# Deeper PSUM rotation and software-pipelined h·W stages in the last two graph-convolution layers

A Trainium2 kernel in raw Bass, reviewed for correctness before it was run.

## The reference

~~~python
import numpy as np
import jax
import jax.numpy as jnp
def _softmax(x, axis=-1):
    return jax.nn.softmax(x, axis=axis)
def _gelu(x):
    return jax.nn.gelu(x, approximate=True)
def _silu(x):
    return jax.nn.silu(x)
def _sigmoid(x):
    return jax.nn.sigmoid(x)
def _layernorm(x, axis=-1, eps=1e-05):
    m = jnp.mean(x, axis=axis, keepdims=True)
    v = jnp.var(x, axis=axis, keepdims=True)
    return (x - m) / jnp.sqrt(v + eps)
def _scatter_add(tgt, idx, src, axis=0):
    return tgt.at[idx].add(src)
def _segment_sum(src, seg, n):
    return jax.ops.segment_sum(src, seg, n)
kernel_name = 'mk_gnn_preln_d4_gnn_r32_41b06c'
def setup_inputs(seed: int=0):
    np.random.seed(seed)
    _w = jnp.asarray
    def _rec_inputs():
        import jax
        import jax.numpy as jnp
        _gk = jax.random.key(seed)
        x = -0.0001006 + 1 * jax.random.normal(jax.random.fold_in(_gk, 1), (3125, 96), jnp.float32)
        _s = jax.random.randint(jax.random.fold_in(_gk, 2), (50000,), 0, 3125, jnp.int32)
        _d = jax.random.randint(jax.random.fold_in(_gk, 3), (50000,), 0, 3125, jnp.int32)
        _loop = jnp.arange(3125, dtype=jnp.int32)
        src = jnp.concatenate([_s, _d, _loop])
        dst = jnp.concatenate([_d, _s, _loop])
        _o = jnp.argsort(dst, stable=True)
        src = src[_o]
        dst = dst[_o]
        edge_attr_64 = 0.000189758 + 1.00013 * jax.random.normal(jax.random.fold_in(_gk, 11), (103125, 64), jnp.float32)
        edge_weight = jax.random.uniform(jax.random.fold_in(_gk, 13), (103125,), jnp.float32, 0.0, 0.999998)
        return (x, src, dst, edge_attr_64, edge_weight)
    x, src, dst, edge_attr_64, edge_weight = _rec_inputs()
    def _L0_gnn_setup():
        import jax, jax.numpy as jnp
        import numpy as np
        K = 10
        ALPHA = 0.1
        BETA = 0.9
        N_NODES = 50000
        N_EDGES = 25000
        D_FEAT = 96
        key = jax.random.key(seed)
        k1, k2, k3 = jax.random.split(key, 3)
        x = jax.random.normal(k1, (N_NODES, D_FEAT), dtype=jnp.float32)
        row = jax.random.randint(k2, (N_EDGES,), 0, N_NODES, dtype=jnp.int64)
        col = jax.random.randint(k3, (N_EDGES,), 0, N_NODES, dtype=jnp.int64)
        edge_index = jnp.stack([row, col], axis=0)
        return {'x': x, 'edge_index': edge_index}
    _L0_gnn_all = _L0_gnn_setup()
    _L0_gnn_in = {k: v for k, v in _L0_gnn_all.items() if k in ()}
    del _L0_gnn_all
    def _L1_gnn_setup():
        import jax, jax.numpy as jnp
        import numpy as np
        N, E = (50000, 25000)
        NODE_DIM, EDGE_DIM = (96, 64)
        IN_DIM = 2 * NODE_DIM + EDGE_DIM
        key = jax.random.key(seed)
        k = jax.random.split(key, 7)
        h = jax.random.normal(k[0], (N, NODE_DIM), dtype=jnp.float32)
        edge_index = jax.random.randint(k[1], (2, E), 0, N, dtype=jnp.int64)
        edge_attr = jax.random.normal(k[2], (E, EDGE_DIM), dtype=jnp.float32)
        s = 1.0 / np.sqrt(IN_DIM)
        W_e = jax.random.uniform(k[3], (IN_DIM, NODE_DIM), jnp.float32, -s, s)
        b_e = jax.random.uniform(k[4], (NODE_DIM,), jnp.float32, -s, s)
        W_n = jax.random.uniform(k[5], (IN_DIM, NODE_DIM), jnp.float32, -s, s)
        b_n = jax.random.uniform(k[6], (NODE_DIM,), jnp.float32, -s, s)
        return {'h': h, 'edge_index': edge_index, 'edge_attr': edge_attr, 'W_e': W_e, 'b_e': b_e, 'W_n': W_n, 'b_n': b_n}
    _L1_gnn_all = _L1_gnn_setup()
    _L1_gnn_in = {k: v for k, v in _L1_gnn_all.items() if k in ('W_e', 'b_e', 'W_n', 'b_n')}
    del _L1_gnn_all
    def _L2_gnn_setup():
        import jax, jax.numpy as jnp
        import numpy as np
        EPS = 1e-05
        def _gcn_conv(x, edge_index, W, b):
            h = x @ W
            src, dst = (edge_index[0], edge_index[1])
            msgs = h[src]
            agg = jax.ops.segment_sum(msgs, dst, num_segments=x.shape[0])
            return agg + b
        def _graph_norm(x, weight, bias, mean_scale):
            mean = jnp.mean(x, axis=0, keepdims=True)
            xc = x - mean_scale * mean
            var = jnp.mean(xc * xc, axis=0, keepdims=True)
            return xc * jax.lax.rsqrt(var + EPS) * weight + bias
        key = jax.random.key(seed)
        ks = jax.random.split(key, 8)
        N, E, D = (50000, 25000, 96)
        x = jax.random.normal(ks[0], (N, D), dtype=jnp.float32)
        edge_index = jax.random.randint(ks[1], (2, E), 0, N, dtype=jnp.int32)
        s = 1.0 / np.sqrt(D)
        W1 = jax.random.normal(ks[2], (D, D), dtype=jnp.float32) * s
        b1 = jnp.zeros((D,), dtype=jnp.float32)
        W2 = jax.random.normal(ks[3], (D, D), dtype=jnp.float32) * s
        b2 = jnp.zeros((D,), dtype=jnp.float32)
        gn1_w = jnp.ones((D,), dtype=jnp.float32)
        gn1_b = jnp.zeros((D,), dtype=jnp.float32)
        gn1_a = jnp.ones((D,), dtype=jnp.float32)
        gn2_w = jnp.ones((D,), dtype=jnp.float32)
        gn2_b = jnp.zeros((D,), dtype=jnp.float32)
        gn2_a = jnp.ones((D,), dtype=jnp.float32)
        return {'x': x, 'edge_index': edge_index, 'W1': W1, 'b1': b1, 'W2': W2, 'b2': b2, 'gn1_w': gn1_w, 'gn1_b': gn1_b, 'gn1_a': gn1_a, 'gn2_w': gn2_w, 'gn2_b': gn2_b, 'gn2_a': gn2_a}
    _L2_gnn_all = _L2_gnn_setup()
    _L2_gnn_in = {k: v for k, v in _L2_gnn_all.items() if k in ('W1', 'b1', 'W2', 'b2', 'gn1_w', 'gn1_b', 'gn1_a', 'gn2_w', 'gn2_b', 'gn2_a')}
    del _L2_gnn_all
    def _L3_gnn_setup():
        import jax, jax.numpy as jnp
        import numpy as np
        N_NODES = 50000
        N_EDGES = 25000
        FEAT = 96
        def gcn_conv(x, edge_index, edge_weight, W, b, n_nodes):
            row, col = (edge_index[0], edge_index[1])
            loop = jnp.arange(n_nodes, dtype=edge_index.dtype)
            row = jnp.concatenate([row, loop])
            col = jnp.concatenate([col, loop])
            ew = jnp.concatenate([edge_weight, jnp.ones((n_nodes,), x.dtype)])
            deg = jax.ops.segment_sum(ew, col, num_segments=n_nodes)
            dinv = jnp.where(deg > 0, jax.lax.rsqrt(deg), jnp.zeros_like(deg))
            norm = dinv[row] * ew * dinv[col]
            h = x @ W
            msg = h[row] * norm[:, None]
            out = jax.ops.segment_sum(msg, col, num_segments=n_nodes)
            return out + b
        key = jax.random.key(seed)
        k = jax.random.split(key, 6)
        x = jax.random.normal(k[0], (N_NODES, FEAT), dtype=jnp.float32)
        edge_index = jax.random.randint(k[1], (2, N_EDGES), 0, N_NODES, dtype=jnp.int64)
        edge_weight = jax.random.uniform(k[2], (N_EDGES,), dtype=jnp.float32)
        s = 1.0 / np.sqrt(FEAT)
        W1 = jax.random.normal(k[3], (FEAT, FEAT), dtype=jnp.float32) * s
        W2 = jax.random.normal(k[4], (FEAT, FEAT), dtype=jnp.float32) * s
        b1 = jnp.zeros((FEAT,), dtype=jnp.float32)
        b2 = jnp.zeros((FEAT,), dtype=jnp.float32)
        return {'x': x, 'edge_index': edge_index, 'edge_weight': edge_weight, 'W1': W1, 'b1': b1, 'W2': W2, 'b2': b2}
    _L3_gnn_all = _L3_gnn_setup()
    _L3_gnn_in = {k: v for k, v in _L3_gnn_all.items() if k in ('W1', 'b1', 'W2', 'b2')}
    del _L3_gnn_all
    return {'x': x, 'src': src, 'dst': dst, 'edge_attr_64': edge_attr_64, 'edge_weight': edge_weight, 'L1_gnn_W_e': _L1_gnn_in['W_e'], 'L1_gnn_b_e': _L1_gnn_in['b_e'], 'L1_gnn_W_n': _L1_gnn_in['W_n'], 'L1_gnn_b_n': _L1_gnn_in['b_n'], 'L2_gnn_W1': _L2_gnn_in['W1'], 'L2_gnn_b1': _L2_gnn_in['b1'], 'L2_gnn_W2': _L2_gnn_in['W2'], 'L2_gnn_b2': _L2_gnn_in['b2'], 'L2_gnn_gn1_w': _L2_gnn_in['gn1_w'], 'L2_gnn_gn1_b': _L2_gnn_in['gn1_b'], 'L2_gnn_gn1_a': _L2_gnn_in['gn1_a'], 'L2_gnn_gn2_w': _L2_gnn_in['gn2_w'], 'L2_gnn_gn2_b': _L2_gnn_in['gn2_b'], 'L2_gnn_gn2_a': _L2_gnn_in['gn2_a'], 'L3_gnn_W1': _L3_gnn_in['W1'], 'L3_gnn_b1': _L3_gnn_in['b1'], 'L3_gnn_W2': _L3_gnn_in['W2'], 'L3_gnn_b2': _L3_gnn_in['b2']}
def reference(x, src, dst, edge_attr_64, edge_weight, L1_gnn_W_e, L1_gnn_b_e, L1_gnn_W_n, L1_gnn_b_n, L2_gnn_W1, L2_gnn_b1, L2_gnn_W2, L2_gnn_b2, L2_gnn_gn1_w, L2_gnn_gn1_b, L2_gnn_gn1_a, L2_gnn_gn2_w, L2_gnn_gn2_b, L2_gnn_gn2_a, L3_gnn_W1, L3_gnn_b1, L3_gnn_W2, L3_gnn_b2):
    import jax
    import jax.numpy as jnp
    def _L0_gnn_ref(x, edge_index):
        import jax, jax.numpy as jnp
        import numpy as np
        K = 10
        ALPHA = 0.1
        BETA = 0.9
        N_NODES = 50000
        N_EDGES = 25000
        D_FEAT = 96
        n = x.shape[0]
        row, col = (edge_index[0], edge_index[1])
        ones = jnp.ones((edge_index.shape[1],), dtype=x.dtype)
        deg_row = jnp.maximum(jax.ops.segment_sum(ones, row, num_segments=n), 1.0)
        deg_col = jnp.maximum(jax.ops.segment_sum(ones, col, num_segments=n), 1.0)
        w = jax.lax.rsqrt(deg_row[row] * deg_col[col])
        def spmm(feat):
            msg = feat[col] * w[:, None]
            return jax.ops.segment_sum(msg, row, num_segments=n)
        h = x
        out = h
        for _ in range(K):
            out = spmm(out) * BETA + h * ALPHA
        theta = BETA ** K + ALPHA * sum((BETA ** i for i in range(K)))
        return out / jnp.asarray(theta, dtype=x.dtype)
    def _L1_gnn_ref(h, edge_index, edge_attr, W_e, b_e, W_n, b_n):
        import jax, jax.numpy as jnp
        import numpy as np
        N, E = (50000, 25000)
        NODE_DIM, EDGE_DIM = (96, 64)
        IN_DIM = 2 * NODE_DIM + EDGE_DIM
        src, dst = (edge_index[0], edge_index[1])
        concat = jnp.concatenate([h[src], h[dst], edge_attr], axis=-1)
        gates = jax.nn.sigmoid(concat @ W_e + b_e)
        messages = jax.nn.softplus(concat @ W_n + b_n)
        gated = gates * messages
        n = h.shape[0]
        h_new = jax.ops.segment_sum(gated, dst, num_segments=n)
        edge_count = jax.ops.segment_sum(jnp.ones((dst.shape[0],), h.dtype), dst, num_segments=n)
        edge_count = jnp.clip(edge_count, 1.0, None)[:, None]
        return h + h_new / edge_count
    def _L2_gnn_ref(x, edge_index, W1, b1, W2, b2, gn1_w, gn1_b, gn1_a, gn2_w, gn2_b, gn2_a):
        import jax, jax.numpy as jnp
        import numpy as np
        EPS = 1e-05
        def _gcn_conv(x, edge_index, W, b):
            h = x @ W
            src, dst = (edge_index[0], edge_index[1])
            msgs = h[src]
            agg = jax.ops.segment_sum(msgs, dst, num_segments=x.shape[0])
            return agg + b
        def _graph_norm(x, weight, bias, mean_scale):
            mean = jnp.mean(x, axis=0, keepdims=True)
            xc = x - mean_scale * mean
            var = jnp.mean(xc * xc, axis=0, keepdims=True)
            return xc * jax.lax.rsqrt(var + EPS) * weight + bias
        identity = x
        h = _gcn_conv(x, edge_index, W1, b1)
        h = _graph_norm(h, gn1_w, gn1_b, gn1_a)
        h = jax.nn.relu(h)
        h = h + identity
        identity = h
        h2 = _gcn_conv(h, edge_index, W2, b2)
        h2 = _graph_norm(h2, gn2_w, gn2_b, gn2_a)
        h2 = jax.nn.relu(h2)
        h2 = h2 + identity
        return h2
    def _L3_gnn_ref(x, edge_index, edge_weight, W1, b1, W2, b2):
        import jax, jax.numpy as jnp
        import numpy as np
        N_NODES = 50000
        N_EDGES = 25000
        FEAT = 96
        def gcn_conv(x, edge_index, edge_weight, W, b, n_nodes):
            row, col = (edge_index[0], edge_index[1])
            loop = jnp.arange(n_nodes, dtype=edge_index.dtype)
            row = jnp.concatenate([row, loop])
            col = jnp.concatenate([col, loop])
            ew = jnp.concatenate([edge_weight, jnp.ones((n_nodes,), x.dtype)])
            deg = jax.ops.segment_sum(ew, col, num_segments=n_nodes)
            dinv = jnp.where(deg > 0, jax.lax.rsqrt(deg), jnp.zeros_like(deg))
            norm = dinv[row] * ew * dinv[col]
            h = x @ W
            msg = h[row] * norm[:, None]
            out = jax.ops.segment_sum(msg, col, num_segments=n_nodes)
            return out + b
        n = x.shape[0]
        h = gcn_conv(x, edge_index, edge_weight, W1, b1, n)
        h = jax.nn.relu(h)
        h = gcn_conv(h, edge_index, edge_weight, W2, b2, n)
        return jax.nn.log_softmax(h, axis=1)
    edge_index = jnp.stack([src, dst])
    h = jnp.maximum(_layernorm(x, axis=-1), 0.0)
    x = x + _L0_gnn_ref(h, edge_index)
    h = jnp.maximum(_layernorm(x, axis=-1), 0.0)
    x = x + _L1_gnn_ref(h, edge_index, edge_attr_64, L1_gnn_W_e, L1_gnn_b_e, L1_gnn_W_n, L1_gnn_b_n)
    h = jnp.maximum(_layernorm(x, axis=-1), 0.0)
    x = x + _L2_gnn_ref(h, edge_index, L2_gnn_W1, L2_gnn_b1, L2_gnn_W2, L2_gnn_b2, L2_gnn_gn1_w, L2_gnn_gn1_b, L2_gnn_gn1_a, L2_gnn_gn2_w, L2_gnn_gn2_b, L2_gnn_gn2_a)
    h = jnp.maximum(_layernorm(x, axis=-1), 0.0)
    x = x + _L3_gnn_ref(h, edge_index, edge_weight, L3_gnn_W1, L3_gnn_b1, L3_gnn_W2, L3_gnn_b2)
    return x
_drawn_inputs = setup_inputs
def setup_inputs(seed=0):
    import zlib
    import numpy as np
    out = dict(_drawn_inputs(seed))
    spreads = {'L2_gnn_b1': (0.0, 0.8),
     'L2_gnn_b2': (0.0, 0.8),
     'L2_gnn_gn1_w': (1.0, 0.2),
     'L2_gnn_gn1_b': (0.0, 0.33),
     'L2_gnn_gn1_a': (1.0, 0.2),
     'L2_gnn_gn2_w': (1.0, 0.2),
     'L2_gnn_gn2_b': (0.0, 0.339),
     'L2_gnn_gn2_a': (1.0, 0.2),
     'L3_gnn_b1': (0.0, 0.43),
     'L3_gnn_b2': (0.0, 0.271)}
    factors = {'edge_attr_64': 8.0, 'edge_weight': 8.0, 'L1_gnn_b_e': 8.0, 'L1_gnn_b_n': 8.0}
    for name, (base, spread) in spreads.items():
        noise = np.random.default_rng([zlib.crc32(name.encode()), seed]).standard_normal(out[name].shape)
        drawn = base * np.exp(spread * noise) if base else spread * noise
        out[name] = jnp.asarray(drawn.astype(out[name].dtype))
    for name, factor in factors.items():
        out[name] = (out[name] * factor).astype(out[name].dtype)
    return out
~~~

## The kernel before

This version passed the check below.

Parts that the change does not touch are left out, as marked.

~~~python
from contextlib import ExitStack
import concourse.bass as bass
from concourse import mybir
F32, F16, BF16 = mybir.dt.float32, mybir.dt.float16, mybir.dt.bfloat16
I32, I16 = mybir.dt.int32, mybir.dt.int16
ALU = mybir.AluOpType
ACT = mybir.ActivationFunctionType
AX = mybir.AxisListType
P = 128
N, D, E, DE = 3125, 96, 103125, 64
NT = -(-N // P)
NP = NT * P
LAST = N - (NT - 1) * P
ET = 896
EG = ET // P
WIN = 8
NW = NP // WIN
WPT = P // WIN
WC = WIN * NT
CH = 4
SE = 6
NO_NODE = 4000
QG = 5
TCLAMP = -(-E // P)
ETC = TCLAMP + 16
ETB = TCLAMP + CH
K_STEPS, ALPHA, BETA = 10, 0.1, 0.9
THETA = BETA ** K_STEPS + ALPHA * sum(BETA ** i for i in range(K_STEPS))
LN_EPS = 1e-5
USCALE = 64.0
RING = 5
EVAC0 = 7
LOSCALE = 2048.0
class Scope:
    def __init__(self, nc, ctx, stage):
        self.nc, self.ctx, self.stage = nc, ctx, stage
    def sb(self, name, shape, dt):
        return self.ctx.enter_context(self.nc.sbuf_tensor(f"{self.stage}_{name}", shape, dt))
    def ps(self, name, shape, dt=F32):
        return self.ctx.enter_context(self.nc.psum_tensor(f"{self.stage}_{name}", shape, dt))
    def sem(self, name):
        return self.ctx.enter_context(self.nc.semaphore(f"{self.stage}_{name}"))
# ... lines 43 to 166 left out
def build_matrices(nc, tab_d, key, smod, wpart, CT, indeg, C_d, W_d):
    with ExitStack() as ctx:
# ... lines 169 to 172 left out
        wbase = m.sb("wbase", [P, NW], F32)
        ident = m.sb("ident16", [P, P], F16)
        kw = m.sb("kw", [P, 3, CH], F16)
        M = m.sb("M", [P, 3, WC, CH], BF16)
        S = m.sb("S", [P, 3, 4, P, CH], BF16)
        Cblk = m.sb("Cblk", [P, NT, P], F16)
        Wblk = m.sb("Wblk", [P, NT, P], F32)
        rowh = Cblk[:, 0, :]
        win = m.ps("win", [P, 4, 512])
        tp = m.ps("tp", [P, 4, 8, P], F16)
        s_const = m.sem("constants_made")
        s_tab = m.sem("table_loaded")
# ... lines 185 to 192 left out
        s_xused = m.sem("more_operands_used")
        s_tp = m.sem("tile_transposed")
        s_ct = m.sem("transposed_out")
        s_cst = m.sem("C_stored")
# ... lines 197 to 229 left out
        def _(dve):
            dve.wait_ge(s_const, NT + 3)
            nc.vector.tensor_tensor(ident[:, :], rowh, colsS[:, :, 0], ALU.is_equal).then_inc(s_const, 1)
            dve.wait_ge(s_tab, 16)
            def operands(slot, w, t, keys, hots, made, n):
                nc.vector.tensor_scalar(kw[:, slot, :], key[:, bass.ds(t, CH)], wbase[:, bass.ds(w, 1)], 1000.0,
                                        ALU.subtract, ALU.min).then_inc(keys, 1)
                nc.vector.tensor_tensor(S[:, slot, 0, :, :], colsS[:, :, :],
                                        smod[:, bass.ds(t, CH)].unsqueeze(1).to_broadcast([P, P, CH]),
# ... lines 239 to 265 left out
        def _(pe):
# ... lines 267 to 286 left out
            with pe.Fori(0, NT) as j:
# ... lines 288 to 304 left out
                for g in range(5):
                    if g == 4:
                        pe.wait_ge(s_ct, j * 5 + 5)
                    for k in range(5):
                        mm = pe.transpose(tp[:, g % 4, k, :], Cblk[:, 5 * g + k, :], ident[:, :])
                    mm.then_inc(s_tp, 1)
        @block.scalar
        def _(act):
            act.preload_act_table(ACT.Copy)
            with act.Fori(0, NT) as j:
                act.wait_ge(s_cst, j * 16 + 1)
                act.wait_ge(s_wst, j * 16 + 1)
                with act.Fori(0, WPT // 4) as q:
                    w0 = j * WPT + q * 4
                    for b in range(4):
                        at = q * (4 * WIN) + b * WIN
                        act.wait_ge(s_built, w0 + b + 3)
                        nc.scalar.activation(Cblk[:, :, bass.ds(at, WIN)],
                                             win[:, b, 0:WC].rearrange("p (k d) -> p k d", d=WIN),
                                             ACT.Copy, scale=0.5).then_inc(s_evac, 1)
                        nc.scalar.activation(Wblk[:, :, bass.ds(at, WIN)],
                                             win[:, b, WC:2 * WC].rearrange("p (k d) -> p k d", d=WIN),
                                             ACT.Copy).then_inc(s_evac, 1)
                for g in range(5):
                    act.wait_ge(s_tp, j * 5 + g + 1)
                    nc.scalar.activation(CT[:, bass.ds(j, 1), g * 5 * P:(g + 1) * 5 * P],
                                         tp[:, g % 4, 0:5, :].rearrange("p k d -> p (k d)").unsqueeze(1), ACT.Copy,
                                         accum_out=indeg[:, bass.ds(j * 5 + g, 1)]).then_inc(s_ct, 1)
def layernorm_relu(nc, do, act_do, x, out, stat, scratch, eps=LN_EPS):
    mean, var, rstd = stat[:, 0, :], stat[:, 1, :], stat[:, 2, :]
    do(nc.vector.tensor_reduce(mean, x, AX.X, ALU.add))
    do(nc.vector.tensor_scalar(mean, mean, 1.0 / D, None, ALU.mult))
    do(nc.vector.tensor_tensor(out, x, mean.unsqueeze(2).to_broadcast([P, NT, D]), ALU.subtract))
    do(nc.vector.tensor_tensor(scratch, out, out, ALU.mult))
    do(nc.vector.tensor_reduce(var, scratch, AX.X, ALU.add))
# ... lines 340 to 343 left out
def propagate(nc, x_in, CT, indeg, x_out_d):
    with ExitStack() as ctx:
# ... lines 346 to 349 left out
        U = m.sb("U", [P, 2, NT, 2, D], F16)
# ... lines 351 to 357 left out
        lo, s, v, d = (h[:, i * RING:(i + 1) * RING, :] for i in range(4))
        acc = m.ps("acc", [P, RING, 512])
        deg = m.ps("deg", [P, 512])
        s_x = m.sem("x_loaded")
        s_one = m.sem("one_made")
# ... lines 363 to 383 left out
        def _(dve):
# ... lines 385 to 399 left out
            do(nc.vector.reciprocal(dr[:, :], dr[:, :]))
            do(nc.vector.tensor_scalar(gd[:, :], dc[:, :], ALPHA * USCALE, None, ALU.mult))
            do(nc.vector.scalar_tensor_tensor(a[:, :], dr[:, :], 2.0 * BETA, dc[:, :], ALU.mult, ALU.mult))
            do(nc.vector.tensor_scalar(c[:, :], dr[:, :], 2.0 * BETA / USCALE / THETA, None, ALU.mult))
            do(nc.vector.tensor_tensor(g[:, :, :], h[:, :, :], gd[:, :].unsqueeze(2).to_broadcast([P, NT, D]), ALU.mult))
            do(nc.vector.scalar_tensor_tensor(x[:, :, :], h[:, :, :], ALPHA / THETA, x[:, :, :], ALU.mult, ALU.add))
            do(nc.vector.tensor_scalar(h[:, :, :], g[:, :, :], 1.0 / ALPHA, None, ALU.mult))
            do(nc.vector.tensor_copy(U[:, 0, :, 0, :], h[:, :, :]))
            do(nc.vector.tensor_tensor(h[:, :, :], h[:, :, :], U[:, 0, :, 0, :], ALU.subtract))
            do(nc.vector.tensor_scalar(U[:, 0, :, 1, :], h[:, :, :], LOSCALE, None, ALU.mult))
            dve.sem_inc(s_u, NT)
            def step(nxt, at, n):
                for k in range(NT):
                    dve.wait_ge(s_lo, n + k + 1 + RING)
                    nc.vector.tensor_tensor(s[:, k % RING, :], lo[:, k % RING, :], acc[:, k % RING, 0:D], ALU.add).then_inc(s_s, 1)
                    dve.wait_ge(s_s, n + k + 1 + RING)
                    if nxt is None:
                        nc.vector.scalar_tensor_tensor(x[:, k, :], s[:, k % RING, :], c[:, k:k + 1], x[:, k, :],
                                                       ALU.mult, ALU.add).then_inc(s_fin, 1)
# ... lines 419 to 421 left out
                    dve.wait_ge(s_hi, n + k + 1)
                    nc.vector.tensor_tensor(d[:, k % RING, :], v[:, k % RING, :], U[:, nxt, k, 0, :], ALU.subtract).then_inc(s_d, 1)
            with dve.Fori(0, K_STEPS - 2, 2) as i:
                for b in range(2):
                    step(1 - b, b, i * NT + b * NT)
            step(1, 0, (K_STEPS - 2) * NT)
            step(None, 1, (K_STEPS - 1) * NT)
        @block.scalar
        def _(act):
# ... lines 431 to 435 left out
            def step(nxt, n):
                for k in range(NT + 1):
                    if k < NT:
                        act.wait_ge(s_acc, n + k + 1)
                        nc.scalar.activation(lo[:, k % RING, :], acc[:, k % RING, D:2 * D], ACT.Copy,
                                             scale=1.0 / LOSCALE).then_inc(s_lo, 1)
                        if nxt is not None:
                            act.wait_ge(s_new, n + k + 1)
                            nc.scalar.activation(U[:, nxt, k, 0, :], v[:, k % RING, :], ACT.Copy).then_inc(s_hi, 1)
                    if k >= 1 and nxt is not None:
                        act.wait_ge(s_d, n + k)
                        nc.scalar.activation(U[:, nxt, k - 1, 1, :], d[:, (k - 1) % RING, :], ACT.Copy,
                                             scale=LOSCALE).then_inc(s_u, 1)
            with act.Fori(0, K_STEPS - 2, 2) as i:
                for b in range(2):
                    step(1 - b, i * NT + b * NT)
            step(1, (K_STEPS - 2) * NT)
            step(None, (K_STEPS - 1) * NT)
        @block.tensor
        def _(pe):
# ... lines 456 to 479 left out
def node_terms(nc, x_in, We, be, Wn, bn, P_d, x, Q3):
    D2 = 2 * D
    with ExitStack() as ctx:
# ... lines 483 to 486 left out
        colno = m.sb("colno", [P, P], F32)
        ident = m.sb("ident", [P, P], F32)
        W = m.sb("W", [D, 2, D2], F32)
        bias = m.sb("bias", [P, D2], F32)
        hT = m.sb("hT", [D, 2, P], F32)
        Pn = m.sb("Pn", [P, NT, D2], F32)
        Qf = m.sb("Qf", [P, NT, D2], F32)
        tp = m.ps("tp", [P, 2, 512])
        prod = m.ps("prod", [P, 2, 512])
        s_x = m.sem("x_loaded")
        s_w = m.sem("weights_loaded")
# ... lines 498 to 502 left out
        s_h = m.sem("h_made")
        s_tp = m.sem("h_turned")
        s_hT = m.sem("turned_h_out")
        s_pr = m.sem("products_done")
        s_P = m.sem("source_terms_out")
        s_Q = m.sem("target_terms_out")
# ... lines 509 to 528 left out
        def _(dve):
# ... lines 530 to 533 left out
            dve.wait_ge(s_c, 2)
            nc.vector.tensor_tensor(ident[:, :], rowno[:, :], colno[:, :], ALU.is_equal).then_inc(s_id, 1)
            dve.wait_ge(s_x, 16)
            layernorm_relu(nc, do, root, x[:, :, :], h[:, :, :], stat, Qf[:, :, 0:D])
# ... lines 538 to 544 left out
            do(nc.vector.tensor_copy(Q3[:, :, 0, :], Qf[:, :, :]))
            do(nc.vector.tensor_tensor(Qf[:, :, :], Qf[:, :, :], Q3[:, :, 0, :], ALU.subtract))
            do(nc.vector.tensor_copy(Q3[:, :, 1, :], Qf[:, :, :]))
            do(nc.vector.tensor_tensor(Qf[:, :, :], Qf[:, :, :], Q3[:, :, 1, :], ALU.subtract))
            do(nc.vector.tensor_copy(Q3[:, :, 2, :], Qf[:, :, :]))
        @block.scalar
        def _(act):
            act.wait_ge(s_var, 1)
            nc.scalar.sqrt(stat[:, 2, :], stat[:, 1, :]).then_inc(s_root, 1)
            for k in range(NT):
                act.wait_ge(s_tp, k + 1)
                nc.scalar.activation(hT[:, k % 2, :], tp[0:D, k % 2, 0:P], ACT.Copy).then_inc(s_hT, 1)
                act.wait_ge(s_pr, k + 1)
                nc.scalar.activation(Pn[:, k, :], prod[:, k % 2, 0:D2], ACT.Copy).then_inc(s_P, 1)
        @block.tensor
        def _(pe):
# ... lines 561 to 563 left out
            for k in range(NT + 1):
                if k < NT:
                    if k >= 2:
                        pe.wait_ge(s_hT, k - 1)
                    pe.transpose(tp[0:D, k % 2, 0:P], h[:, k, :], ident[:, :]).then_inc(s_tp, 1)
                if k >= 1:
                    pe.wait_ge(s_hT, k)
                    if k >= 3:
                        pe.wait_ge(s_Q, k - 2)
                    pe.matmul(prod[:, (k - 1) % 2, 0:2 * D2], hT[:, (k - 1) % 2, :],
                              W[:, :, :].rearrange("p s f -> p (s f)"), start=True, stop=True).then_inc(s_pr, 1)
def gated_edges(nc, x_in, src_cols, dst_cols, w_cols, attr, We, be, Wn, bn, tab_d, row_d, P_d, x_out_d, wdeg):
    D2 = 2 * D
    with ExitStack() as ctx:
# ... lines 578 to 593 left out
        R = m.sb("R", [P, 2, SE, D2], F32)
# ... lines 595 to 598 left out
        G = m.sb("G", [P, 2, SE, D + 2], F32)
        zp = [m.ps(f"zp{h}", [P, SE // 2, 512]) for h in range(2)]
        acc = [m.ps(f"acc{h}", [P, 512]) for h in range(2)]
        s_c = m.sem("constants_made")
        s_tab = m.sem("ranges_loaded")
# ... lines 604 to 611 left out
        s_hot = m.sem("onehots_made")
        s_hT = m.sem("turned_onehots_made")
        s_att = m.sem("attribute_products_done")
        s_z = m.sem("z_summed")
# ... lines 616 to 639 left out
        def _(sp):
# ... lines 641 to 649 left out
            with sp.Fori(0, NT) as j:
                t0, end = ranges(sp, bounds, j)
                with sp.Fori(t0, end, 2 * SE) as t:
                    p = sp.snap(n)
                    for h in range(2):
                        first = t + h * SE
                        sp.wait_ge(s_hT, p + h + 1)
                        sp.sem_inc(s_taken, 1)
                        sp.dma_start(rows[:, h, :], row_d[:, bass.ds(first * P, SE * P)].to_broadcast([P, SE * P])).then_inc(s_rows[h], 16)
# ... lines 659 to 669 left out
        def _(pool):
# ... lines 671 to 678 left out
            with pool.Fori(0, NT) as j:
                t0, end = ranges(pool, bounds, j)
                with pool.Fori(t0, end, 2 * SE):
                    pool.reg_add(loads, loads, 16)
                    loaded = pool.snap(loads)
                    for h in range(2):
                        pool.wait_ge(s_ix[h], loaded)
                        pool.sem_inc(s_taken, 1)
                        for u in range(SE):
                            nc.gpsimd.indirect_dma_start(
                                R[:, h, u, :], None, P_d,
                                bass.IndirectOffsetOnAxis(ap=srcs[:, h, u:u + 1], axis=0)).then_inc(s_R[h], 16)
        @block.vector
        def _(dve):
# ... lines 693 to 713 left out
            def turned(h, j, loaded):
                dve.wait_ge(s_rows[h], loaded)
                nc.vector.tensor_scalar(hotT[:, h, :, :].rearrange("p u e -> p (u e)"), rows[:, h, :],
                                        nodeno[:, bass.ds(j, 1)], None, ALU.is_equal).then_inc(s_hT, 1)
            def onehots(h, t, j):
                nc.vector.tensor_copy(G[:, h, :, D:D + 1], ew[:, bass.ds(t + h * SE, SE)].unsqueeze(2))
# ... lines 720 to 731 left out
            def logs(h, p):
# ... lines 733 to 735 left out
                nc.vector.scalar_tensor_tensor(z[:, h, :, 0:D], z[:, h, :, 0:D], 0.0, y[:, h, :, 0:D],
                                               ALU.min, ALU.subtract).then_inc(s_ms, 1)
            def gated(h, p):
                dve.wait_ge(s_g, p + 2)
# ... lines 740 to 774 left out
            do(nc.vector.tensor_copy(wdeg[:, :], agg[:, :, D]))
            do(nc.vector.tensor_scalar(cnt, agg[:, :, D + 1], 1.0, None, ALU.max))
            do(nc.vector.reciprocal(cnt, cnt))
            do(nc.vector.tensor_tensor(agg[:, :, 0:D], agg[:, :, 0:D], cnt.unsqueeze(2).to_broadcast([P, NT, D]), ALU.mult))
# ... lines 779 to 810 left out
        def _(pe):
            pe.sem_inc(s_add, 2)
            pe.sem_inc(s_att, 2)
            pe.sem_inc(s_hT, 2)
            pe.sem_inc(s_acc, 2)
            pe.sem_inc(s_hot, 2)
# ... lines 817 to 824 left out
            def sums(h, p, loaded, j):
# ... lines 826 to 830 left out
                mm.then_inc(s_att, 1)
                pe.wait_ge(s_hT, p + 3)
                for u in range(SE):
                    for part in range(3):
# ... lines 835 to 859 left out
def residual_gcn(nc, x_in, C_d, layers, x_out_d):
    with ExitStack() as ctx:
        m = Scope(nc, ctx, "layer2")
        C = m.sb("C", [P, NT, NT, P], F16)
        x = m.sb("x", [P, NT, D], F32)
        h = m.sb("h", [P, NT, D], F32)
        cv = m.sb("cv", [P, NT, D], F32)
        U = m.sb("U", [P, NT, 3, D], BF16)
        ident = m.sb("ident", [P, P], F32)
        mask = m.sb("mask", [P, 2, P], F32)
        W = m.sb("W", [D, 2, D], F32)
        vec = m.sb("vec", [P, 2, 4, D], F32)
        stat = m.sb("stat", [P, 3, NT], F32)
        hT = m.sb("hT", [D, 2, P], F32)
        rest = m.sb("rest", [P, 2, D], F32)
        part = m.sb("part", [P, 2, D], F32)
        sq = U[:, :, :, :].rearrange("p k a f -> p (k a f)").bitcast(F32)[:, 0:NT * D].rearrange("p (k f) -> p k f", f=D)
        mu = m.sb("mu", [P, D], F32)
        sd = m.sb("sd", [P, D], F32)
        tp = m.ps("tp", [P, 2, 512])
        acc = m.ps("acc", [P, 4, 512])
        tot = m.ps("tot", [P, 2, 512])
        s_x = m.sem("x_loaded")
        s_par = m.sem("parameters_loaded")
        s_C = [m.sem(f"C_loaded{q}") for q in range(5)]
        s_c = m.sem("iotas_made")
        s_id = m.sem("identity_made")
        s_v = m.sem("dve_chain")
        s_a = m.sem("act_chain")
        s_var = m.sem("root_wanted")
        s_root = m.sem("root_made")
        s_h = m.sem("h_made")
        s_tp = m.sem("h_turned")
        s_hT = m.sem("turned_h_out")
        s_pr = m.sem("hW_done")
        s_u0 = m.sem("first_parts_made")
        s_r = m.sem("rests_made")
        s_u1 = m.sem("second_parts_made")
        s_u2 = m.sem("third_parts_made")
        s_acc = m.sem("aggregates_done")
        s_p2 = m.sem("third_sums_out")
# ... lines 901 to 908 left out
        NL = len(layers)
# ... lines 910 to 927 left out
        @block.vector
        def _(dve):
            do = Chain(dve, s_v)
            def root(n):
                def wait():
                    dve.sem_inc(s_var, 1)
                    dve.wait_ge(s_root, n)
                return wait
            dve.wait_ge(s_c, 2)
            do(nc.vector.tensor_tensor(ident[:, :], mask[:, 0, :], mask[:, 1, :], ALU.is_equal))
            do(nc.vector.memset(mask[:, 0, :], 1.0))
            nc.vector.tensor_scalar(mask[:, 1, :], mask[:, 1, :], float(LAST), None, ALU.is_lt).then_inc(s_id, 1)
            dve.wait_ge(s_x, 16)
            layernorm_relu(nc, do, root(1), x[:, :, :], h[:, :, :], stat, cv[:, :, :])
            dve.wait_ge(s_par, 16 * 5 * NL)
            for i in range(NL):
                base = i * NT
                dve.sem_inc(s_h, 1)
                for k in range(NT):
                    dve.wait_ge(s_u0, base + k + 1)
                    nc.vector.tensor_tensor(rest[:, k % 2, :], tp[:, k % 2, P:P + D], U[:, k, 0, :],
                                            ALU.subtract).then_inc(s_r, 1)
                    dve.wait_ge(s_u1, base + k + 1)
                    nc.vector.tensor_tensor(U[:, k, 2, :], rest[:, k % 2, :], U[:, k, 1, :],
                                            ALU.subtract).then_inc(s_u2, 1)
                for j in range(NT):
                    dve.wait_ge(s_p2, base + j + 1)
                    do(nc.vector.scalar_tensor_tensor(part[:, j % 2, :], acc[:, j % 4, D:2 * D], 2.0,
                                                      part[:, j % 2, :], ALU.mult, ALU.add))
                    do(nc.vector.scalar_tensor_tensor(part[:, j % 2, :], acc[:, j % 4, 0:D], 2.0,
                                                      part[:, j % 2, :], ALU.mult, ALU.add))
                    nc.vector.tensor_tensor(cv[:, j, :], part[:, j % 2, :], vec[:, i, 0, :], ALU.add).then_inc(s_cv, 1)
                dve.wait_ge(s_sum, i + 1)
                do(nc.vector.scalar_tensor_tensor(mu[:, :], tot[:, 0, 0:D], 1.0 / N, vec[:, i, 3, :], ALU.mult, ALU.mult))
                do(nc.vector.tensor_tensor(cv[:, :, :], cv[:, :, :], mu[:, :].unsqueeze(1).to_broadcast([P, NT, D]), ALU.subtract))
                dve.sem_inc(s_xc, 1)
                dve.wait_ge(s_sqs, (i + 1) * 5)
                do(nc.vector.tensor_scalar(mu[:, :], tot[:, 1, 0:D], 1.0 / N, LN_EPS, ALU.mult, ALU.add))
                root(2 + i)()
                do(nc.vector.reciprocal(sd[:, :], sd[:, :]))
                do(nc.vector.tensor_tensor(sd[:, :], sd[:, :], vec[:, i, 1, :], ALU.mult))
                do(nc.vector.tensor_tensor(cv[:, :, :], cv[:, :, :], sd[:, :].unsqueeze(1).to_broadcast([P, NT, D]), ALU.mult))
                do(nc.vector.tensor_tensor(cv[:, :, :], cv[:, :, :], vec[:, i, 2, :].unsqueeze(1).to_broadcast([P, NT, D]), ALU.add))
                do(nc.vector.scalar_tensor_tensor(h[:, :, :], cv[:, :, :], 0.0, h[:, :, :], ALU.max, ALU.add))
            nc.vector.tensor_tensor(x[:, :, :], x[:, :, :], h[:, :, :], ALU.add).then_inc(s_fin, 1)
        @block.scalar
        def _(act):
            act.wait_ge(s_var, 1)
            nc.scalar.sqrt(stat[:, 2, :], stat[:, 1, :]).then_inc(s_root, 1)
            for i in range(NL):
                base = i * NT
                for k in range(NT):
                    act.wait_ge(s_tp, base + k + 1)
                    nc.scalar.activation(hT[:, k % 2, :], tp[0:D, k % 2, 0:P], ACT.Copy).then_inc(s_hT, 1)
                    act.wait_ge(s_pr, base + k + 1)
                    nc.scalar.activation(U[:, k, 0, :], tp[:, k % 2, P:P + D], ACT.Copy).then_inc(s_u0, 1)
                    act.wait_ge(s_r, base + k + 1)
                    nc.scalar.activation(U[:, k, 1, :], rest[:, k % 2, :], ACT.Copy).then_inc(s_u1, 1)
                for j in range(NT):
                    act.wait_ge(s_acc, base + j + 1)
                    if base + j >= 2:
                        act.wait_ge(s_cv, base + j - 1)
                    nc.scalar.activation(part[:, j % 2, :], acc[:, j % 4, 2 * D:3 * D], ACT.Copy,
                                         scale=2.0).then_inc(s_p2, 1)
                act.wait_ge(s_xc, i + 1)
                for q in range(5):
                    nc.scalar.activation(sq[:, 5 * q:5 * q + 5, :], cv[:, 5 * q:5 * q + 5, :], ACT.Square).then_inc(s_sq, 1)
                act.wait_ge(s_var, 2 + i)
                nc.scalar.sqrt(sd[:, :], mu[:, :]).then_inc(s_root, 1)
        @block.tensor
        def _(pe):
            pe.wait_ge(s_id, 1)
            pe.wait_ge(s_par, 16 * 5 * NL)
            for i in range(NL):
                base = i * NT
                pe.wait_ge(s_h, i + 1)
                for k in range(NT + 1):
                    if k < NT:
                        if k >= 2:
                            pe.wait_ge(s_r, base + k - 1)
                        pe.transpose(tp[0:D, k % 2, 0:P], h[:, k, :], ident[:, :]).then_inc(s_tp, 1)
                    if k >= 1:
                        pe.wait_ge(s_hT, base + k)
                        pe.matmul(tp[:, (k - 1) % 2, P:P + D], hT[:, (k - 1) % 2, :], W[:, i, :],
                                  start=True, stop=True).then_inc(s_pr, 1)
                for j in range(NT + 2):
                    if j < NT:
                        if base + j >= 4:
                            pe.wait_ge(s_cv, base + j - 3)
                        if i == 0 and j % 5 == 0:
                            pe.wait_ge(s_C[j // 5], 5 * 16)
                        for k in range(NT):
                            if j == 0:
                                pe.wait_ge(s_u2, base + k + 1)
                            mm = pe.matmul(acc[:, j % 4, 0:3 * D], C[:, j, k, :],
                                           U[:, k, :, :].rearrange("p a f -> p (a f)"),
                                           start=(k == 0), stop=(k == NT - 1))
                        mm.then_inc(s_acc, 1)
                    if j >= 2:
                        t = j - 2
                        pe.wait_ge(s_cv, base + t + 1)
                        mm = pe.matmul(tot[:, 0, 0:D], mask[:, int(t == NT - 1), :], cv[:, t, :],
                                       start=(t == 0), stop=(t == NT - 1))
                mm.then_inc(s_sum, 1)
                for q in range(5):
                    pe.wait_ge(s_sq, i * 5 + q + 1)
                    for u in range(5):
                        t = 5 * q + u
                        mm = pe.matmul(tot[:, 1, 0:D], mask[:, int(t == NT - 1), :], sq[:, t, :],
                                       start=(t == 0), stop=(t == NT - 1))
                    mm.then_inc(s_sqs, 1)
def stream_plan(orders, slots):
    holder, last, uses, loads = [None] * slots, [None] * slots, [], []
    for u, j in enumerate(j for order in orders for j in order):
        hit = j in holder
        if not hit:
            s = holder.index(None) if None in holder else min(range(slots), key=lambda q: last[q])
            loads.append((j, s, last[s]))
            holder[s] = j
# ... lines 1047 to 1050 left out
def weighted_gcn(nc, x_in, W_d, wdeg, layers, out):
    RW = 12
    orders = (list(range(NT)), list(range(NT))[::-1])
    uses, loads = stream_plan(orders, RW)
    with ExitStack() as ctx:
        m = Scope(nc, ctx, "layer3")
        ring = m.sb("ring", [P, RW, NT, P], F32)
        x = m.sb("x", [P, NT, D], F32)
        h = m.sb("h", [P, NT, D], F32)
        V = m.sb("V", [P, NT, D], F32)
        ident = m.sb("ident", [P, P], F32)
        colno = m.sb("colno", [P, P], F32)
        W = m.sb("W", [D, 2, D], F32)
        bias = m.sb("bias", [P, 2, D], F32)
        stat = m.sb("stat", [P, 3, NT], F32)
        dinv = m.sb("dinv", [P, NT], F32)
        pos = m.sb("pos", [P, NT], F32)
        hT = m.sb("hT", [D, 2, P], F32)
        part = m.sb("part", [P, 2, D], F32)
        tp = m.ps("tp", [P, 2, 512])
        acc = m.ps("acc", [P, 4, 512])
        s_x = m.sem("x_loaded")
        s_par = m.sem("parameters_loaded")
        s_W = [m.sem(f"W_slot{s}_loaded") for s in range(RW)]
        s_c = m.sem("iotas_made")
        s_v = m.sem("dve_chain")
        s_var = m.sem("root_wanted")
        s_root = m.sem("root_made")
        s_h = m.sem("h_made")
        s_tp = m.sem("h_turned")
        s_hT = m.sem("turned_h_out")
        s_pr = m.sem("hV_done")
        s_V = m.sem("scaled_made")
        s_acc = m.sem("aggregates_done")
        s_o = m.sem("conv_tiles_made")
        s_exp = m.sem("exponentials_wanted")
        s_e = m.sem("exponentials_made")
        s_st = m.sem("out_stored")
        s_fin = m.sem("out_made")
        block = ctx.enter_context(nc.Block())
        NL = len(layers)
        @block.sync
        def _(sp):
# ... lines 1094 to 1097 left out
            for j, s, freed in loads:
                if freed is not None:
                    sp.wait_ge(s_acc, freed + 1)
                sp.dma_start(ring[:, s, :, :].rearrange("p k d -> p (k d)"), W_d[j, :, :]).then_inc(s_W[s], 16)
# ... lines 1102 to 1105 left out
        def _(pool):
            nc.gpsimd.iota(colno[:, :], pattern=[[1, P]], base=0, channel_multiplier=0,
                           allow_small_or_imprecise_dtypes=True).then_inc(s_c, 1)
            nc.gpsimd.iota(ident[:, :], pattern=[[0, P]], base=0, channel_multiplier=1,
                           allow_small_or_imprecise_dtypes=True).then_inc(s_c, 1)
        @block.vector
        def _(dve):
# ... lines 1113 to 1116 left out
                    dve.wait_ge(s_root, n)
                return wait
            dve.wait_ge(s_c, 2)
            do(nc.vector.tensor_tensor(ident[:, :], ident[:, :], colno[:, :], ALU.is_equal))
            do(nc.vector.tensor_scalar(dinv[:, :], wdeg[:, :], 1.0, None, ALU.add))
            do(nc.vector.tensor_scalar(pos[:, :], dinv[:, :], 0.0, None, ALU.is_gt))
            do(nc.vector.tensor_scalar(dinv[:, :], dinv[:, :], 1e-30, None, ALU.max))
            root(1)()
            do(nc.vector.reciprocal(dinv[:, :], dinv[:, :]))
            do(nc.vector.tensor_tensor(dinv[:, :], dinv[:, :], pos[:, :], ALU.mult))
            dve.wait_ge(s_x, 16)
            layernorm_relu(nc, do, root(2), x[:, :, :], h[:, :, :], stat, V[:, :, :])
            dve.wait_ge(s_par, 16 * 2 * NL)
            for i in range(NL):
                base = i * NT
                dve.sem_inc(s_h, 1)
                for k in range(NT):
                    dve.wait_ge(s_pr, base + k + 1)
                    nc.vector.tensor_scalar(V[:, k, :], tp[:, k % 2, P:P + D], dinv[:, k:k + 1], None,
                                            ALU.mult).then_inc(s_V, 1)
                for n, j in enumerate(orders[i]):
                    dve.wait_ge(s_acc, base + n + 1)
                    if n == 0:
                        dve.wait_ge(s_V, base + NT)
                    do(nc.vector.tensor_tensor(part[:, n % 2, :], acc[:, n % 4, 0:D], V[:, j, :], ALU.add))
                    nc.vector.scalar_tensor_tensor(h[:, j, :], part[:, n % 2, :], dinv[:, j:j + 1], bias[:, i, :],
                                                   ALU.mult, ALU.add).then_inc(s_o, 1)
                dve.wait_ge(s_o, base + NT)
                if i == 0:
                    do(nc.vector.tensor_scalar(h[:, :, :], h[:, :, :], 0.0, None, ALU.max))
            top, tot = stat[:, 0, :], stat[:, 1, :]
            do(nc.vector.tensor_reduce(top, h[:, :, :], AX.X, ALU.max))
            do(nc.vector.tensor_tensor(h[:, :, :], h[:, :, :], top.unsqueeze(2).to_broadcast([P, NT, D]), ALU.subtract))
            dve.sem_inc(s_exp, 1)
            do(nc.vector.tensor_tensor(x[:, :, :], x[:, :, :], h[:, :, :], ALU.add))
            dve.wait_ge(s_e, 1)
            do(nc.vector.tensor_reduce(tot, V[:, :, :], AX.X, ALU.add))
            dve.sem_inc(s_exp, 1)
            dve.wait_ge(s_e, 2)
            nc.vector.tensor_tensor(x[:, :, :], x[:, :, :], stat[:, 2, :].unsqueeze(2).to_broadcast([P, NT, D]),
                                    ALU.subtract).then_inc(s_fin, 1)
        @block.scalar
        def _(act):
            act.wait_ge(s_var, 1)
            nc.scalar.sqrt(dinv[:, :], dinv[:, :]).then_inc(s_root, 1)
            act.wait_ge(s_var, 2)
            nc.scalar.sqrt(stat[:, 2, :], stat[:, 1, :]).then_inc(s_root, 1)
            for i in range(NL):
                for k in range(NT):
                    act.wait_ge(s_tp, i * NT + k + 1)
                    nc.scalar.activation(hT[:, k % 2, :], tp[0:D, k % 2, 0:P], ACT.Copy).then_inc(s_hT, 1)
            act.wait_ge(s_exp, 1)
            nc.scalar.activation(V[:, :, :], h[:, :, :], ACT.Exp).then_inc(s_e, 1)
            act.wait_ge(s_exp, 2)
            nc.scalar.activation(stat[:, 2, :], stat[:, 1, :], ACT.Ln).then_inc(s_e, 1)
        @block.tensor
        def _(pe):
            pe.wait_ge(s_par, 16 * 2 * NL)
            seen = {}
            for i in range(NL):
                base = i * NT
                pe.wait_ge(s_h, i + 1)
                for k in range(NT + 1):
                    if k < NT:
                        if k >= 2:
                            pe.wait_ge(s_V, base + k - 1)
                        pe.transpose(tp[0:D, k % 2, 0:P], h[:, k, :], ident[:, :]).then_inc(s_tp, 1)
                    if k >= 1:
                        pe.wait_ge(s_hT, base + k)
                        pe.matmul(tp[:, (k - 1) % 2, P:P + D], hT[:, (k - 1) % 2, :], W[:, i, :],
                                  start=True, stop=True).then_inc(s_pr, 1)
                for n in range(NT):
                    j, s, load = uses[base + n]
                    if base + n >= 4:
                        pe.wait_ge(s_o, base + n - 3)
                    if load:
                        seen[s] = seen.get(s, 0) + 16
                        pe.wait_ge(s_W[s], seen[s])
                    for k in range(NT):
                        if n == 0:
                            pe.wait_ge(s_V, base + k + 1)
                        mm = pe.matmul(acc[:, n % 4, 0:D], ring[:, s, k, :], V[:, k, :],
                                       start=(k == 0), stop=(k == NT - 1))
                    mm.then_inc(s_acc, 1)
def gnn(nc, x, src_cols, dst_cols, dst_rows, attr, w_cols, We, be, Wn, bn, W1, b1, W2, b2,
        g1w, g1b, g1a, g2w, g2b, g2a, V1, c1, V2, c2, out):
    tab_d = nc.dram_tensor("range_table", [QG * P, 2], I16, kind="Internal").ap()
    C_d = nc.dram_tensor("C_blocks", [NT, P, NP], F16, kind="Internal").ap()
    W_d = nc.dram_tensor("W_blocks", [NT, P, NP], F32, kind="Internal").ap()
    row_d = nc.dram_tensor("target_rows", [1, ET * P], I16, kind="Internal").ap()
    P_d = nc.dram_tensor("source_terms", [NP, 2 * D], F32, kind="Internal").ap()
    x1_d, x2_d, x3_d = (nc.dram_tensor(f"x_after_{i}", [NP, D], F32, kind="Internal").ap() for i in range(3))
    with ExitStack() as outer:
        o = Scope(nc, outer, "all6")
        indeg = o.sb("indeg", [P, NT * 5], F32)
        CT = o.sb("CT", [P, NT, NP], F16)
# ... lines 1213 to 1226 left out
def kernel(x, src, dst, edge_attr_64, edge_weight, L1_gnn_W_e, L1_gnn_b_e, L1_gnn_W_n, L1_gnn_b_n,
# ... lines 1228 to 1255 left out
    for name, a in arrays.items():
        a = arrays[name] = np.ascontiguousarray(a)
        args[name] = nc.dram_tensor(f"in_{name}", a.shape, mybir.dt.from_np(a.dtype), kind="ExternalInput").ap()
    out = nc.dram_tensor("out", (NP, D), F32, kind="ExternalOutput").ap()
# ... lines 1260 to 1263 left out
~~~

## The change

The per-tile chain of transpose, weight product and operand split in `residual_gcn` is software-pipelined, so that the tensor, scalar and vector engines work on neighbouring tiles instead of waiting on one another. The `tp` PSUM buffer grows from two banks to four in both `residual_gcn` and `weighted_gcn`, and a transpose waits only for the tile four places back. To keep `residual_gcn` within eight banks, the graph-norm totals `tot` now live in banks 2 and 3 of `tp`, which are idle once the products are finished. The arithmetic is meant to stay the same.

~~~diff
--- before.py
+++ after.py
@@ -875,11 +875,11 @@
         part = m.sb("part", [P, 2, D], F32)
         sq = U[:, :, :, :].rearrange("p k a f -> p (k a f)").bitcast(F32)[:, 0:NT * D].rearrange("p (k f) -> p k f", f=D)
         mu = m.sb("mu", [P, D], F32)
         sd = m.sb("sd", [P, D], F32)
-        tp = m.ps("tp", [P, 2, 512])
+        tp = m.ps("tp", [P, 4, 512])
         acc = m.ps("acc", [P, 4, 512])
-        tot = m.ps("tot", [P, 2, 512])
+        tot = tp[:, 2:4, :]
         s_x = m.sem("x_loaded")
         s_par = m.sem("parameters_loaded")
         s_C = [m.sem(f"C_loaded{q}") for q in range(5)]
         s_c = m.sem("iotas_made")
@@ -942,15 +942,17 @@
             dve.wait_ge(s_par, 16 * 5 * NL)
             for i in range(NL):
                 base = i * NT
                 dve.sem_inc(s_h, 1)
-                for k in range(NT):
-                    dve.wait_ge(s_u0, base + k + 1)
-                    nc.vector.tensor_tensor(rest[:, k % 2, :], tp[:, k % 2, P:P + D], U[:, k, 0, :],
-                                            ALU.subtract).then_inc(s_r, 1)
-                    dve.wait_ge(s_u1, base + k + 1)
-                    nc.vector.tensor_tensor(U[:, k, 2, :], rest[:, k % 2, :], U[:, k, 1, :],
-                                            ALU.subtract).then_inc(s_u2, 1)
+                for k in range(NT + 1):
+                    if k < NT:
+                        dve.wait_ge(s_u0, base + k + 1)
+                        nc.vector.tensor_tensor(rest[:, k % 2, :], tp[:, k % 4, P:P + D], U[:, k, 0, :],
+                                                ALU.subtract).then_inc(s_r, 1)
+                    if k >= 1:
+                        dve.wait_ge(s_u1, base + k)
+                        nc.vector.tensor_tensor(U[:, k - 1, 2, :], rest[:, (k - 1) % 2, :], U[:, k - 1, 1, :],
+                                                ALU.subtract).then_inc(s_u2, 1)
                 for j in range(NT):
                     dve.wait_ge(s_p2, base + j + 1)
                     do(nc.vector.scalar_tensor_tensor(part[:, j % 2, :], acc[:, j % 4, D:2 * D], 2.0,
                                                       part[:, j % 2, :], ALU.mult, ALU.add))
@@ -975,15 +977,18 @@
             act.wait_ge(s_var, 1)
             nc.scalar.sqrt(stat[:, 2, :], stat[:, 1, :]).then_inc(s_root, 1)
             for i in range(NL):
                 base = i * NT
-                for k in range(NT):
-                    act.wait_ge(s_tp, base + k + 1)
-                    nc.scalar.activation(hT[:, k % 2, :], tp[0:D, k % 2, 0:P], ACT.Copy).then_inc(s_hT, 1)
-                    act.wait_ge(s_pr, base + k + 1)
-                    nc.scalar.activation(U[:, k, 0, :], tp[:, k % 2, P:P + D], ACT.Copy).then_inc(s_u0, 1)
-                    act.wait_ge(s_r, base + k + 1)
-                    nc.scalar.activation(U[:, k, 1, :], rest[:, k % 2, :], ACT.Copy).then_inc(s_u1, 1)
+                for k in range(NT + 2):
+                    if k < NT:
+                        act.wait_ge(s_tp, base + k + 1)
+                        nc.scalar.activation(hT[:, k % 2, :], tp[0:D, k % 4, 0:P], ACT.Copy).then_inc(s_hT, 1)
+                    if k >= 2:
+                        act.wait_ge(s_r, base + k - 1)
+                        nc.scalar.activation(U[:, k - 2, 1, :], rest[:, k % 2, :], ACT.Copy).then_inc(s_u1, 1)
+                    if 1 <= k <= NT:
+                        act.wait_ge(s_pr, base + k)
+                        nc.scalar.activation(U[:, k - 1, 0, :], tp[:, (k - 1) % 4, P:P + D], ACT.Copy).then_inc(s_u0, 1)
                 for j in range(NT):
                     act.wait_ge(s_acc, base + j + 1)
                     if base + j >= 2:
                         act.wait_ge(s_cv, base + j - 1)
@@ -1002,14 +1007,14 @@
                 base = i * NT
                 pe.wait_ge(s_h, i + 1)
                 for k in range(NT + 1):
                     if k < NT:
-                        if k >= 2:
-                            pe.wait_ge(s_r, base + k - 1)
-                        pe.transpose(tp[0:D, k % 2, 0:P], h[:, k, :], ident[:, :]).then_inc(s_tp, 1)
+                        if k >= 4:
+                            pe.wait_ge(s_r, base + k - 3)
+                        pe.transpose(tp[0:D, k % 4, 0:P], h[:, k, :], ident[:, :]).then_inc(s_tp, 1)
                     if k >= 1:
                         pe.wait_ge(s_hT, base + k)
-                        pe.matmul(tp[:, (k - 1) % 2, P:P + D], hT[:, (k - 1) % 2, :], W[:, i, :],
+                        pe.matmul(tp[:, (k - 1) % 4, P:P + D], hT[:, (k - 1) % 2, :], W[:, i, :],
                                   start=True, stop=True).then_inc(s_pr, 1)
                 for j in range(NT + 2):
                     if j < NT:
                         if base + j >= 4:
@@ -1066,9 +1071,9 @@
         dinv = m.sb("dinv", [P, NT], F32)
         pos = m.sb("pos", [P, NT], F32)
         hT = m.sb("hT", [D, 2, P], F32)
         part = m.sb("part", [P, 2, D], F32)
-        tp = m.ps("tp", [P, 2, 512])
+        tp = m.ps("tp", [P, 4, 512])
         acc = m.ps("acc", [P, 4, 512])
         s_x = m.sem("x_loaded")
         s_par = m.sem("parameters_loaded")
         s_W = [m.sem(f"W_slot{s}_loaded") for s in range(RW)]
@@ -1131,9 +1136,9 @@
                 base = i * NT
                 dve.sem_inc(s_h, 1)
                 for k in range(NT):
                     dve.wait_ge(s_pr, base + k + 1)
-                    nc.vector.tensor_scalar(V[:, k, :], tp[:, k % 2, P:P + D], dinv[:, k:k + 1], None,
+                    nc.vector.tensor_scalar(V[:, k, :], tp[:, k % 4, P:P + D], dinv[:, k:k + 1], None,
                                             ALU.mult).then_inc(s_V, 1)
                 for n, j in enumerate(orders[i]):
                     dve.wait_ge(s_acc, base + n + 1)
                     if n == 0:
@@ -1163,9 +1168,9 @@
             nc.scalar.sqrt(stat[:, 2, :], stat[:, 1, :]).then_inc(s_root, 1)
             for i in range(NL):
                 for k in range(NT):
                     act.wait_ge(s_tp, i * NT + k + 1)
-                    nc.scalar.activation(hT[:, k % 2, :], tp[0:D, k % 2, 0:P], ACT.Copy).then_inc(s_hT, 1)
+                    nc.scalar.activation(hT[:, k % 2, :], tp[0:D, k % 4, 0:P], ACT.Copy).then_inc(s_hT, 1)
             act.wait_ge(s_exp, 1)
             nc.scalar.activation(V[:, :, :], h[:, :, :], ACT.Exp).then_inc(s_e, 1)
             act.wait_ge(s_exp, 2)
             nc.scalar.activation(stat[:, 2, :], stat[:, 1, :], ACT.Ln).then_inc(s_e, 1)
@@ -1177,14 +1182,14 @@
                 base = i * NT
                 pe.wait_ge(s_h, i + 1)
                 for k in range(NT + 1):
                     if k < NT:
-                        if k >= 2:
-                            pe.wait_ge(s_V, base + k - 1)
-                        pe.transpose(tp[0:D, k % 2, 0:P], h[:, k, :], ident[:, :]).then_inc(s_tp, 1)
+                        if k >= 4:
+                            pe.wait_ge(s_V, base + k - 3)
+                        pe.transpose(tp[0:D, k % 4, 0:P], h[:, k, :], ident[:, :]).then_inc(s_tp, 1)
                     if k >= 1:
                         pe.wait_ge(s_hT, base + k)
-                        pe.matmul(tp[:, (k - 1) % 2, P:P + D], hT[:, (k - 1) % 2, :], W[:, i, :],
+                        pe.matmul(tp[:, (k - 1) % 4, P:P + D], hT[:, (k - 1) % 2, :], W[:, i, :],
                                   start=True, stop=True).then_inc(s_pr, 1)
                 for n in range(NT):
                     j, s, load = uses[base + n]
                     if base + n >= 4:
~~~

## The check

The check is the build for the chip, then a run in the instruction-level simulator with its race detector on. The run must end, and the outputs must be finite and agree with the reference within bounds. The ways it can end:

A. it passes
B. a data race: two accesses to the same memory (SBUF, PSUM or DRAM) that nothing orders, a PSUM bank conflict among them
C. a semaphore race: a wait that different increments can meet, or an increment or clear that is not ordered with a wait and can change what the wait sees
D. deadlock or hang: instructions wait on each other for ever, whether the build finds the cycle, the simulator stops, or the run times out
E. NaN or inf turns up in an output or on the way
F. wrong values: finite, but they differ from the reference by more than the check allows
G. a read of memory that was never written or still holds another tile's data, or an access out of bounds
H. the build refuses the kernel: no space, an operand or instruction that the hardware rules do not allow, or a check of the builder such as low-precision accumulation
I. the chip stops the program with an error

## The review, before the run

**PSUM space.** In `residual_gcn`, `tp` takes four banks and `acc` four, and `tot = tp[:, 2:4, :]` adds none: eight in all. `weighted_gcn` goes from six banks to eight. `build_matrices` already fills eight in the passing version. Indexing a sliced tensor again is already done with `lo, s, v, d`.

**`tp` banks, `residual_gcn`.** The order on bank k%4 is transpose k, ACT copy to `hT`, matmul k, ACT copy to `U[..0..]`, DVE `rest`, transpose k+4.
- Matmul k waits `s_hT >= base+k+1`.
- U0(k) waits `s_pr`, and `rest` k waits `s_u0`.
- Transpose k waits `s_r >= base+k-3`, which is `rest` k-4.

Every link is closed, so no two engines share a bank. At a layer's start the first four transposes skip the `s_r` wait. `s_h` covers them, because DVE raises it only after a chained operation that follows all reads of `tp` and `tot`.

**`tot` alias.** Banks 2 and 3 last hold tiles 22 and 23. PE passes `s_u2 >= base+25` at j=0 before any `tot` matmul, and DVE issues all its `rest` reads before the last U2. The first-matmul clear covers one bank, per the Trainium skill's PSUM page. Totals in bank 2, squares in bank 3 and `acc` therefore do not disturb each other.

**`hT`, two slots, `residual_gcn`.** ACT writes hT(k) in trip k. In trip k-1 it waited `s_pr >= base+k-1`, so matmul k-2 has finished with the slot.

**`rest`, two slots.**
- ACT reads slot k-2 for U1(k-2). DVE waits `s_u1 >= base+k-1` in trip k-1 before going on to `rest` k.
- U2(k-1) reads `rest` k-1, made on the same engine. The `s_u1` it waits for was raised after ACT waited `s_r >= base+k`, so that read-after-write has a semaphore path.
- U2(k-2) reads slot k%2, and the very next DVE operation, `rest` k, overwrites it. The wait between them is `s_u0 >= base+k+1`; through ACT it proves only `rest` k-1, which precedes U2(k-2). This write-after-read rests on DVE program order alone. The engine is a strict FIFO, and the skill's VectorE page describes a flush before the next operation starts. The hazard it measures is read-after-write. This is safe unless the detector demands a semaphore for same-engine write-after-read.

**Counts and deadlock, NT=25.**
- Per layer: 25 each of `s_tp`, `s_hT`, `s_pr`, `s_u0`, `s_r`, `s_u1` and `s_u2`.
- ACT runs 27 trips: hT for k=0..24, U0 for k=1..25, U1 for k=2..26.
- DVE runs 26 trips; its last waits `s_u1 >= base+25`, met by ACT trip 26.
- ACT trip k needs `rest` k-2, which needs U0(k-2) from trip k-1 and U1(k-4) from trip k-2. It also needs matmul k-1, which needs hT(k-1) from trip k-1. Every dependency points backwards.
- Each semaphore here has one incrementing engine.

**`weighted_gcn`.** Transpose k now waits V(k-4), which frees its bank. The old `s_V` wait also ordered matmul k-2 before hT(k), since ACT waits only `s_tp`. What remains is PE order: matmul k-2 precedes transpose k, whose completion raises `s_tp`. The skill's TensorE page says matmuls complete in program order. The passing kernel already relies on this when a `ring` slot is reloaded after one `s_acc` increment that stands for 25 matmuls. V(k) reads `tp[:, k % 4, ...]` after `s_pr`, and no `% 2` index on `tp` remains in the shown code of either layer.

**Numerics and initialisation.** The operations and operands per tile are unchanged. The `sq` alias of `U` is still separated by `s_sum`, `s_xc` and `s_h`. Every PSUM region is written before it is read.

**Least trusted place:** `rest` k directly after U2(k-2) on DVE, then `hT` in `weighted_gcn`.

Chances: A 0.79, B 0.13, C 0.01, D 0.02, E 0.01, F 0.02, G 0.01, H 0.01, I 0.00.

Forecast: A.

## The result

The version failed with a data race.

~~~text
RaceCondition: Single-core race (core 0)
WRITE(layer2_rest) without proper synchronization with prior op READ(layer2_rest) which is DVE instruction #3664, but this WRITE is only synchronized with DVE instructions through #3663.
Prior Instruction I-6945 : DVE TensorTensor wait:S[layer2_second_parts_made]>=1 out=[dt.bfloat16@layer2_U_set+192:[[7200, 128], [1, 96]]] in=[dt.float32@layer2_rest_set:[[192, 128], [1, 96]], dt.bfloat16@layer2_U_set+96:[[7200, 128], [1, 96]]] op=AluOpType.subtract  update:S[layer2_third_parts_made]++1
Current Instruction I-6947 : DVE TensorTensor wait:S[layer2_first_parts_made]>=3 out=[dt.float32@layer2_rest_set:[[192, 128], [1, 96]]] in=[dt.float32@layer2_tp_set+1152:[[2048, 128], [1, 96]], dt.bfloat16@layer2_U_set+576:[[7200, 128], [1, 96]]] op=AluOpType.subtract  update:S[layer2_rests_made]++1
~~~

## The repair

A later version passed the same check. Against the failing version:

~~~diff
--- before.py
+++ after.py
@@ -939,18 +939,20 @@
             nc.vector.tensor_scalar(mask[:, 1, :], mask[:, 1, :], float(LAST), None, ALU.is_lt).then_inc(s_id, 1)
             dve.wait_ge(s_x, 16)
             layernorm_relu(nc, do, root(1), x[:, :, :], h[:, :, :], stat, cv[:, :, :])
             dve.wait_ge(s_par, 16 * 5 * NL)
             for i in range(NL):
                 base = i * NT
                 dve.sem_inc(s_h, 1)
                 for k in range(NT + 1):
                     if k < NT:
+                        if k >= 2:
+                            dve.wait_ge(s_u2, base + k - 1)
                         dve.wait_ge(s_u0, base + k + 1)
                         nc.vector.tensor_tensor(rest[:, k % 2, :], tp[:, k % 4, P:P + D], U[:, k, 0, :],
                                                 ALU.subtract).then_inc(s_r, 1)
                     if k >= 1:
                         dve.wait_ge(s_u1, base + k)
                         nc.vector.tensor_tensor(U[:, k - 1, 2, :], rest[:, (k - 1) % 2, :], U[:, k - 1, 1, :],
                                                 ALU.subtract).then_inc(s_u2, 1)
                 for j in range(NT):
                     dve.wait_ge(s_p2, base + j + 1)
~~~

## Why

**The fault.** `rest` has two slots, chosen by `k % 2`. In the new DVE loop, trip k first writes `rest[:, k % 2, :]` and then runs U2(k-1), which reads `rest[:, (k - 1) % 2, :]`. So the last reader of slot k%2 before `rest` k is U2(k-2), the second instruction of trip k-1. It stands directly in front of `rest` k on the same engine, with only `dve.wait_ge(s_u0, base + k + 1)` between them.

**The pair in the message.** The offsets identify it.
- A tile of `U` takes 3·96 = 288 elements. The prior instruction writes `U_set+192`, which is tile 0, part 2: U2(0).
- The current one reads `U_set+576` (tile 2, part 0) and `tp_set+1152` = 2·512 + 128 (bank 2). Its wait `>=3` gives base = 0 and k = 2.

So it is `rest` 2 overwriting slot 0, which U2(0) reads just before it in program order, in the first layer. This is the first trip in which a slot is reused.

**What the wait proves.** `s_u0` reaches 3 at U0(2), in ACT trip 3. In that trip ACT has already passed `act.wait_ge(s_r, base + k - 1)`, here `s_r >= 2`, which is `rest` 1. PE adds nothing, since transposes 0 to 3 wait for no `s_r`. DVE's order is `rest` 1, U2(0), `rest` 2, so the wait covers DVE up to the instruction just before U2(0). That fits "only synchronized with DVE instructions through #3663" with U2(0) as #3664. That #3663 is `rest` 1 is inferred from this order.

**Why the earlier version passed.** Its DVE order was `rest` 0, U2(0), `rest` 1, U2(1), `rest` 2. ACT ran U1(1), behind `s_r >= 2`, before U0(2). The same `s_u0 >= 3` therefore proved `rest` 1, and there `rest` 1 came after U2(0). Pipelining moved U2(k-2) from before `rest` k-1 to after it. The slot count and the value waited for stayed the same, so the indirect proof came up one instruction short.

**The repair.** Only two lines are added: `if k >= 2:` and `dve.wait_ge(s_u2, base + k - 1)`. U2(0) raises `s_u2` to base+1, so U2(k-2) raises it to base+k-1. The increment belongs to the reading instruction and fires on its completion, so its read is over before `rest` k starts. This gives the ordering itself and does not merely hide the report. It cannot deadlock, because U2(k-2) is earlier in DVE's own order. Trips 0 and 1 need no wait: in the first layer no U2 has yet read the slot, and in the second, DVE's `s_p2` waits of the previous layer already stand behind all of that layer's `s_u2` increments, through PE's waits at j=0.

**What is not involved.** The four-bank `tp`, `tot` as a view of banks 2 and 3, the reordered ACT trips, the `s_r >= base + k - 3` wait and all of `weighted_gcn` are unchanged by the repair, and that version passed.

**Not settled.** Three slots for `rest`, chosen by the tile number modulo 3 at all three uses (in the ACT copy that is `(k - 2) % 3`; `k % 3` there would be the wrong slot), would put `rest` k-1 behind U2(k-3), the last DVE reader of the slot, and by the same reasoning should also pass (not run). Whether wrong numbers would ever have come out is not shown, because the run stopped at the race.

## On a chip

Nothing shown settles this. The Trainium skill's VectorE page calls the engine's flush between operations a start-to-start gap and not a visibility fence, but the stale data it measures is read-after-write, while this is a write after a read on one in-order engine. Harm may never appear; what is certain is that the checker objects.

## The review in hindsight

The review named the cause but chose another letter. It found the pair exactly: "through ACT it proves only `rest` k-1, which precedes U2(k-2). This write-after-read rests on DVE program order alone."

The step that went wrong ends the same item: "This is safe unless the detector demands a semaphore for same-engine write-after-read." The strict FIFO and the flush were taken as enough, and the condition was left open although the check runs with a race detector.

Two things bore on it. The shown code already spends semaphores between neighbouring DVE operations, such as `dve.wait_ge(s_s, n + k + 1 + RING)` in `propagate`, straight after the instruction that raises `s_s`; that pair is a read after a write, so it is a hint and not a proof for this case. And doing the same proof on the old loop would have shown `rest` k-1 standing after U2(k-2). The old pass was thus no evidence that program order satisfies the detector, and the change removed a proof that had existed.

The second suspicion, `hT` in `weighted_gcn`, was closed rightly: the repaired version leaves it alone and passes. So were the banks, the counts and the `tot` alias.

## What to carry to other kernels

When a loop is software-pipelined, redo the slot-reuse proof for every rotating buffer, including those written and read by one engine. Find the last reader of the slot on each engine that reads it, in the new instruction order, then ask which instruction of that engine the writer's wait really reaches through the other engines; one position too early is a race. This race detector does not take program order on the Vector engine as ordering a write after a read, so check that some wait before the write reaches the reader itself, as the repair's wait on the reader's own completion semaphore does.
